# A change to a kernel

A Trainium2 kernel in raw Bass. Each change is traced through the code before it is run; then its result is given, and at the end why.

## The inputs

From the reference program:

~~~python
kernel_name = 'mk_macaron_d1_jaxref_r8_2fffa6'
~~~

The reference program's inputs, by name, type and shape:

~~~text
L0_attn_hidden_states: float32 [8, 256, 512]
L0_attn_Wq: float32 [4096, 512]
L0_attn_Wk: float32 [1024, 512]
L0_attn_Wv: float32 [1024, 512]
L0_attn_Wo: float32 [512, 4096]
L0_ffn_router_w: float32 [512, 16]
L0_ffn_router_b: float32 [16]
L0_ffn_router_bias: float32 [16]
L0_ffn_ew1: float32 [16, 512, 128]
L0_ffn_eb1: float32 [16, 128]
L0_ffn_ew2: float32 [16, 512, 128]
L0_ffn_eb2: float32 [16, 128]
L0_ffn_ew3: float32 [16, 128, 512]
L0_ffn_eb3: float32 [16, 512]
L0_ffn_sw1: float32 [512, 256]
L0_ffn_sb1: float32 [256]
L0_ffn_sw2: float32 [512, 256]
L0_ffn_sb2: float32 [256]
L0_ffn_sw3: float32 [256, 512]
L0_ffn_sb3: float32 [512]
~~~

## The kernel

This version passes the check below. Parts that the changes do not touch are left out, as marked.

~~~python
from contextlib import ExitStack
import concourse.bass as bass
from concourse import mybir
F32 = mybir.dt.float32
F32R = mybir.dt.float32r
ACT = mybir.ActivationFunctionType
ALU = mybir.AluOpType
AX_X = mybir.AxisListType.X
P = 128
BATCH, SEQ, DIM = 8, 256, 512
TOKENS = BATCH * SEQ
TILES = TOKENS // P
KT = DIM // P
CHUNK = 512
CHUNKS = TOKENS // CHUNK
CT = CHUNK // P
EXPERTS, INTER, GROUPS_R = 16, 128, 4
SLICES = EXPERTS + 2
W_UP, W_DOWN = KT * INTER, DIM
W_SLICE = 2 * W_UP + W_DOWN
RAW_SLICE = W_SLICE + 2
HEADS, KV, HD = 32, 8, 128
QPK = HEADS // KV
W_QKV = (QPK + 2) * DIM
W_O = QPK * DIM
EPS = 1e-5
RING = 4
SLOT_TILES = -(-(2 * TILES + EXPERTS - 1) // RING) * RING
TRI_AT = 3 * P + 2 * SEQ
# ... lines 30 to 33 left out
class Semaphores:
    def __init__(self, nc, ctx, tag):
        self.nc, self.ctx, self.tag, self.all = nc, ctx, tag, []
    def __call__(self, name):
        self.all.append(self.ctx.enter_context(self.nc.semaphore(name + self.tag)))
        return self.all[-1]
    def clear(self):
        with self.nc.Block() as block:
            @block.gpsimd
            def _(pool):
                for s in self.all:
                    pool.sem_clear(s)
def each(eng, count, body):
# ... lines 47 to 53 stand in the diff
    stats = ctx.enter_context(nc.sbuf_tensor(f"stats{tag}", [P, TILES, 6], F32))
# ... lines 55 to 70 stand in the diff
                dve.bn_aggr(mean_var[:, t, :], stats[:, t, :]).then_inc(aggr_done, 1)
# ... lines 72 to 88 stand in the diff
            act.wait_ge(aggr_done, TILES)
            act.activation(std[:], mean_var[:, :, 1], ACT.Sqrt, bias=eps[:, 0:1]).then_inc(std_done, 1)
            def two_tiles(pair):
# ... lines 92 to 131 stand in the diff
    pos, half_gate, tile_expert = routed
    n = TILES * EXPERTS
    G3 = (P, TILES, GROUPS_R)
    E3 = (P, TILES, EXPERTS)
    three = "p (t e) -> p t e"
    def sb(name, shape, dt=F32):
        return ctx.enter_context(nc.sbuf_tensor(name + tag, shape, dt))
    lg, ex, sc, eq, cand, one2 = (sb(x, [P, TILES, EXPERTS]) for x in ("lg", "ex", "sc", "eq", "cand", "one2"))
    ms, picks, one = ex, eq, [lg, one2]
    chosen = sb("chosen", [P, TILES + 1, EXPERTS])
    gmax, geq, gcand, keep1, keep2, gleft, pen = (
        sb(x, [P, TILES, GROUPS_R]) for x in ("gmax", "geq", "gcand", "keep1", "keep2", "gleft", "pen"))
# ... lines 144 to 148 left out
    xn = sb("xn", [P, RING, DIM])
    before = xn[:].rearrange("p r d -> p (r d)")[:, 0:SLOT_TILES * EXPERTS].rearrange("p (s e) -> p s e", e=EXPERTS)
# ... lines 151 to 156 left out
    routed_ready, xn_ready = sem("routed_ready"), sem("xn_again")
# ... lines 158 to 160 left out
    with ExitStack() as inner:
        def bank(name, shape):
            return inner.enter_context(nc.psum_tensor(name + tag, shape, F32))
# ... lines 164 to 166 left out
        block = inner.enter_context(nc.Block())
        @block.vector
        def _(dve):
# ... lines 170 to 245 left out
        def _(pool):
            def products(c):
                for j in range(2):
                    s = 2 * c + j
                    pool.wait_ge(silu_done, s + 1)
                    pool.wait_ge(lin_done, s + 1)
                    pool.tensor_tensor(prod[:, j, :], silu[:, j, :], lin[:, j, :], ALU.mult).then_inc(prod_done, 1)
            products(0)
            pool.wait_ge(filled, 16)
            for c in range(CHUNKS):
                for t in range(c * CT, (c + 1) * CT):
                    pool.wait_ge(routed_ready, 2)
                    pool.wait_ge(xn_ready, t + 1)
                    for k in range(2):
                        pool.indirect_dma_start(xslots, bass.IndirectOffsetOnAxis(ap=pos[:, k, t:t + 1], axis=0),
                                                xn[:, t % RING, :], None).then_inc(sent[t % RING], 16)
                if c + 1 < CHUNKS:
                    products(c + 1)
            for i in range(RING):
                pool.wait_ge(sent[i], 32 * (TILES // RING))
        @block.scalar
        def _(act):
            act.wait_ge(shifted, 1)
            act.activation(ex[:], lg[:], ACT.Exp).then_inc(exped, 1)
            act.wait_ge(shared_in, 48)
            for c in range(CHUNKS):
                for j in range(2):
                    s = 2 * c + j
                    act.wait_ge(up1_done, s + 1)
                    if c:
                        act.wait_ge(prod_done, s - 1)
                    act.activation(silu[:, j, :], up1[j][:], ACT.Silu, bias=shared_b[:, j, 0:1]).then_inc(silu_done, 1)
                    act.wait_ge(up2_done, s + 1)
                    if c:
                        act.wait_ge(y_done, c * CT)
                    act.activation(lin[:, j, :], up2[:], ACT.Identity, bias=shared_b[:, j, 1:2]).then_inc(lin_done, 1)
        @block.tensor
        def _(pe):
# ... lines 284 to 312 left out
            for t in range(TILES):
                last = pe.matmul(logits[:, (t + 1) * EXPERTS:n + EXPERTS].rearrange(three, e=EXPERTS), ones_row[:],
# ... lines 315 to 319 left out
            for c in range(CHUNKS):
# ... lines 321 to 324 left out
                for i in range(CT):
                    last = pe.transpose(logits[0:EXPERTS, i * P:(i + 1) * P], picks[:, c * CT + i, :], ident[:])
                last.then_inc(gates_turned, 1)
                down(c)
def run_experts(nc, ctx, sem, pool_sem, tag, ident, W, w_in, b12, b12_in, tile_expert, xslots, yslots):
    def sb(name, shape, dt=F32):
        return ctx.enter_context(nc.sbuf_tensor(name + tag, shape, dt))
    xg, xgt = sb("xg", [P, RING, DIM]), sb("xgt", [P, 2, KT, P])
    act_in, silu, h, ht, yo = sb("act_in", [P, 2, 2 * INTER]), sb("silu_e", [P, 2, INTER]), sb("h", [P, 2, INTER]), sb("ht", [P, 2, P]), sb("yo", [P, RING, DIM])
    x_in = [sem(f"slots_in{i}_") for i in range(RING)]
    y_out = [pool_sem(f"slots_out{i}_") for i in range(RING)]
    turned, xt_copied, upped, biased, silued, multiplied, h_turned, h_copied, downed, y_copied = (
        sem("e_" + x) for x in "turned xt_copied upped biased silued multiplied h_turned h_copied downed y_copied".split())
    with ExitStack() as inner:
        def bank(name, width):
            return [inner.enter_context(nc.psum_tensor(f"{name}{i}{tag}", [P, CHUNK], F32))[:, 0:width] for i in range(2)]
        xt_bank = [b.rearrange("p (k n) -> p k n", k=KT) for b in bank("xtb", DIM)]
        up_bank, ht_bank, y_bank = bank("upb", 2 * INTER), bank("htb", P), bank("yb", DIM)
        block = inner.enter_context(nc.Block())
# ... lines 344 to 349 left out
        def _(sp):
            def step(j, r):
                if not (isinstance(j, int) and j < RING):
                    sp.wait_ge(turned, j - RING + 1)
                sp.dma_start(xg[:, r, :], xslots[bass.ds(j * P, P), :]).then_inc(x_in[r], 16)
            rounds(sp, step)
        @block.gpsimd
        def _(pool):
            def step(j, r):
                pool.wait_ge(y_copied, j + 1)
                pool.dma_start(yslots[bass.ds(j * P, P), :], yo[:, r, :]).then_inc(y_out[r], 16)
            rounds(pool, step)
            for r in range(RING):
                pool.wait_ge(y_out[r], 16 * (SLOT_TILES // RING))
        @block.tensor
        def _(pe):
            def turn(j, r):
                pe.wait_ge(x_in[r], 16 * (j // RING + 1) if isinstance(j, int) else 16 * (j // RING) + 16)
                if not (isinstance(j, int) and j < 2):
                    pe.wait_ge(xt_copied, j - 1)
                for k in range(KT):
                    last = pe.transpose(xt_bank[r % 2][:, k, :], xg[:, r, k * P:(k + 1) * P], ident[:])
                last.then_inc(turned, 1)
            def up(j, b):
                e = pe.value_load(tile_expert[0:1, bass.ds(j, 1)], min_val=0, max_val=EXPERTS - 1)
                pe.wait_ge(xt_copied, j + 1)
                if not (isinstance(j, int) and j < 2):
                    pe.wait_ge(biased, j - 1)
                for k in range(KT):
# ... lines 379 to 404 stand in the diff
            def silu_of(j, b):
                act.wait_ge(biased, j + 1)
                if not (isinstance(j, int) and j < 2):
                    act.wait_ge(multiplied, j - 1)
                act.activation(silu[:, b, :], act_in[:, b, 0:INTER], ACT.Silu).then_inc(silued, 1)
            def copy_out(j, r):
                act.wait_ge(downed, j + 1)
                if not (isinstance(j, int) and j < RING):
                    act.wait_ge(y_out[r], 16 * (j // RING))
                act.activation(yo[:, r, :], y_bank[r % 2], ACT.Copy).then_inc(y_copied, 1)
            def step(j, r):
                act.wait_ge(turned, j + 1)
                if not (isinstance(j, int) and j < 2):
                    act.wait_ge(upped, j - 1)
                act.activation(xgt[:, r % 2, :, :], xt_bank[r % 2], ACT.Copy).then_inc(xt_copied, 1)
                if not (isinstance(j, int) and j < 1):
                    silu_of(j - 1, (r + 1) % 2)
                if not (isinstance(j, int) and j < 2):
                    copy_out(j - 2, (r - 2) % RING)
            rounds(act, step)
            silu_of(SLOT_TILES - 1, 1)
            copy_out(SLOT_TILES - 2, RING - 2)
            copy_out(SLOT_TILES - 1, RING - 1)
        @block.vector
        def _(dve):
            def hidden(j, b):
                e = dve.value_load(tile_expert[0:1, bass.ds(j, 1)], min_val=0, max_val=EXPERTS - 1)
                dve.wait_ge(upped, j + 1)
                if not (isinstance(j, int) and j < 2):
                    dve.wait_ge(multiplied, j - 1)
                dve.tensor_tensor(act_in[:, b, :], up_bank[b], b12[:, e, :], ALU.add).then_inc(biased, 1)
                dve.wait_ge(silued, j + 1)
                dve.wait_ge(biased, j + 1)
                if not (isinstance(j, int) and j < 2):
                    dve.wait_ge(h_turned, j - 1)
                dve.tensor_tensor(h[:, b, :], silu[:, b, :], act_in[:, b, INTER:2 * INTER], ALU.mult).then_inc(multiplied, 1)
            def copy_turned(j, b):
                dve.wait_ge(h_turned, j + 1)
                if not (isinstance(j, int) and j < 2):
# ... lines 444 to 457 stand in the diff
    landed = [pool_sem(f"landed{i}_") for i in range(RING)]
    first_added, added, stored = sem("first_added"), sem("both_added"), sem("stored")
    with nc.Block() as block:
        @block.gpsimd
        def _(pool):
            for t in range(TILES):
                if t >= RING:
                    pool.wait_ge(added, t - RING + 1)
                for k in range(2):
                    pool.indirect_dma_start(got[:, t % RING, k, :], None, yslots,
                                            bass.IndirectOffsetOnAxis(ap=pos[:, k, t:t + 1], axis=0)).then_inc(landed[t % RING], 16)
        @block.vector
        def _(dve):
            def add(t, k, done):
                dve.scalar_tensor_tensor(X[:, t, :], got[:, t % RING, k, :], half_gate[:, k, t:t + 1], X[:, t, :],
                                         ALU.mult, ALU.add).then_inc(done, 1)
            for t in range(TILES):
                dve.wait_ge(landed[t % RING], 32 * (t // RING + 1))
                add(t, 0, first_added)
                dve.wait_ge(first_added, t + 1)
                add(t, 1, added)
        @block.sync
        def _(sp):
            if out_dram is not None:
                for t in range(TILES):
# ... lines 483 to 507 stand in the diff
    NCH = KV * CHUNKS
    scale = float(HD) ** -0.5
    H = HD // 2
    with ExitStack() as inner:
        def bank(name, shape):
            return inner.enter_context(nc.psum_tensor(name, shape, F32))
# ... lines 514 to 528 stand in the diff
                sp.wait_ge(o_low, QPK * g)
                sp.dma_start(raw_o[:], a_dram[g, :, W_QKV:W_QKV + W_O]).then_inc(raw_o_in, 16)
        @block.tensor
        def _(pe):
            def project(n, g, c, i):
# ... lines 534 to 539 stand in the diff
                    for m, (a, b) in enumerate(PARTS):
                        last = pe.matmul(proj[i % 2][:], Wqkv[a][:, i * DIM + k * P:i * DIM + (k + 1) * P],
                                         XT[b][:, k, bass.ds(c * CHUNK, CHUNK)],
                                         start=(k == 0 and m == 0), stop=(k == KT - 1 and m == 2))
                last.then_inc(proj_done, 1)
            def out_proj(n, g, t):
                pe.wait_ge(o_low, QPK * g + QPK)
                pe.wait_ge(ol_done, CT * n + t + 1)
                pe.wait_ge(added, CT * n + max(t - 1, 0))
                for h in range(QPK):
                    for m, (a, b) in enumerate(PARTS):
                        last = pe.matmul(yo[t % 2][:], heads_out[a][:, h, t * P:(t + 1) * P], Wo[b][:, h * DIM:(h + 1) * DIM],
                                         start=(h == 0 and m == 0), stop=(h == QPK - 1 and m == 2))
                last.then_inc(wo_done, 1)
            def turn_v(n):
                pe.wait_ge(vt_copied, n + 1)
                pe.wait_ge(pt_copied, CT * n)
                for t in range(CT):
                    last = pe.transpose(turn[:, t, :], v_turned[:, t * P:(t + 1) * P], ident[:])
                last.then_inc(v_back, 1)
            def scores(n, u):
                pe.wait_ge(rope_add, ROPES * (n + 1))
                pe.wait_ge(masked, CT * n + max(u - 1, 0))
                key_tile = u ^ 1
                for h in range(QPK):
                    last = pe.matmul(score[u % 2][:, h, :], qk[:, 1 + h, u * P:(u + 1) * P],
                                     qk[:, 0, key_tile * P:(key_tile + 1) * P], start=True, stop=True)
                last.then_inc(scored, 1)
            def turn_probs(n, u):
# ... lines 569 to 583 stand in the diff
                    project(n, g, c, i)
                if before:
                    out_proj(*before, 0)
                turn_v(n)
                scores(n, 0)
# ... lines 589 to 592 left out
                turn_probs(n, 0)
                scores(n, 2)
                turn_probs(n, 1)
                scores(n, 3)
                mix(n, 0)
                mix(n, 1)
# ... lines 599 to 606 stand in the diff
                chunk(n, n // CHUNKS, n % CHUNKS, (n - 1, (n - 1) // CHUNKS))
            for t in range(CT):
                out_proj(NCH - 1, KV - 1, t)
        def by_head(eng, body, split_qkv, split_o):
            for i in range(PROJ):
                split_qkv(0, i)
            def head(g, last):
                body(g * CHUNKS, lambda u: None)
                for h in range(QPK):
                    split_o(g, h)
                with eng.Fori(1, CHUNKS - 1) as c:
# ... lines 618 to 626 left out
        def _(act):
# ... lines 628 to 636 left out
            def body(n, after):
                for r in range(ROPES):
                    act.wait_ge(proj_done, PROJ * n + r + 1)
                    act.wait_ge(rope_add, ROPES * n + max(r - 1, 0))
                    act.activation(swapped[0:H, r % 2, :], proj[r % 2][H:HD, :], ACT.Copy)
                    act.activation(swapped[H:HD, r % 2, :], proj[r % 2][0:H, :], ACT.Copy).then_inc(swap_done, 1)
                act.wait_ge(proj_done, PROJ * (n + 1))
                act.wait_ge(v_back, n)
                act.activation(v_turned[:], proj[1][:], ACT.Copy).then_inc(vt_copied, 1)
                act.wait_ge(v_back, n + 1)
                act.wait_ge(pv_done, CT * n)
                act.activation(v[:], turn[:], ACT.Copy).then_inc(v_copied, 1)
                def exp(u):
                    act.wait_ge(sub_done, CT * n + u + 1)
                    act.activation(probs[:, u % 2, :, :], probs[:, u % 2, :, :], ACT.Exp, scale=scale).then_inc(exp_done, 1)
# ... lines 652 to 661 stand in the diff
                copy_turned(1)
                high(0)
                after(0)
                exp(2)
# ... lines 666 to 674 stand in the diff
        @block.gpsimd
        def _(pool):
            def split_qkv(g, i):
                pool.wait_ge(qkv_high, PROJ * g + i + 1)
                cols = slice(i * DIM, (i + 1) * DIM)
                pool.tensor_tensor(Wqkv[1][:, cols], raw_qkv[:, cols], Wqkv[0][:, cols].bitcast(F32), ALU.subtract).then_inc(qkv_low, 1)
            def split_o(g, h):
                pool.wait_ge(o_high, QPK * g + h + 1)
                cols = slice(h * DIM, (h + 1) * DIM)
                pool.tensor_tensor(Wo[1][:, cols], raw_o[:, cols], Wo[0][:, cols].bitcast(F32), ALU.subtract).then_inc(o_low, 1)
            def body(n, after):
                for r in range(ROPES):
                    pool.wait_ge(swap_done, ROPES * n + r + 1)
# ... lines 688 to 690 left out
                def subtract(u):
                    pool.wait_ge(max_done, CT * n + u + 1)
                    pool.tensor_tensor(probs[:, u % 2, :, :], probs[:, u % 2, :, :], bc(row_max[:, u % 2, :], (P, QPK, P)),
                                       ALU.subtract).then_inc(sub_done, 1)
                def divide(u):
                    pool.wait_ge(inv_done, CT * n + u + 1)
                    pool.tensor_tensor(probs[:, u % 2, :, :], probs[:, u % 2, :, :], bc(row_inv[:, u % 2, :], (P, QPK, P)),
                                       ALU.mult).then_inc(p_ready, 1)
                subtract(0)
                subtract(1)
                divide(0)
                divide(1)
                after(0)
# ... lines 704 to 711 stand in the diff
        @block.vector
        def _(dve):
            def multiply(n, r):
                dve.wait_ge(swap_done, ROPES * n + r + 1)
                dve.wait_ge(rope_add, ROPES * n + max(r - 1, 0))
                dve.tensor_tensor(straight[:, r % 2, :].rearrange("p (b s) -> p b s", s=SEQ),
                                  proj[r % 2][:].rearrange("p (b s) -> p b s", s=SEQ),
                                  rotary[:, 0, :].unsqueeze(1).to_broadcast([P, CHUNK // SEQ, SEQ]), ALU.mult).then_inc(rope_mul, 1)
            def add_halves(n, r):
                dve.wait_ge(rope_sin, ROPES * n + r + 1)
                dve.wait_ge(rope_mul, ROPES * n + r + 1)
                dve.wait_ge(scored, CT * n)
                dve.tensor_tensor(qk[:, r, :], straight[:, r % 2, :], swapped[:, r % 2, :], ALU.add).then_inc(rope_add, 1)
            def mask_and_max(n, u):
                dve.wait_ge(scored, CT * n + u + 1)
                dve.wait_ge(p_turned, CT * n + max(u - 1, 0))
                dve.tensor_tensor(probs[:, u % 2, :, :], score[u % 2][:],
                                  masks[:, u % 2, :].unsqueeze(1).to_broadcast([P, QPK, P]), ALU.add).then_inc(masked, 1)
                dve.wait_ge(masked, CT * n + u + 1)
                dve.wait_ge(sub_done, CT * n + max(u - 1, 0))
                dve.tensor_reduce(row_max[:, u % 2, :], probs[:, u % 2, :, :], AX_X, ALU.max).then_inc(max_done, 1)
            def inverse_sum(n, u):
                dve.wait_ge(exp_done, CT * n + u + 1)
                dve.tensor_reduce(row_sum[:, u % 2, :], probs[:, u % 2, :, :], AX_X, ALU.add).then_inc(sum_done, 1)
                dve.wait_ge(sum_done, CT * n + u + 1)
                dve.wait_ge(p_ready, CT * n + max(u - 1, 0))
# ... lines 738 to 744 stand in the diff
                dve.tensor_tensor(X[:, c * CT + t, :], yo[t % 2][:], X[:, c * CT + t, :], ALU.add).then_inc(added, 1)
            def chunk(n, before):
                for r in range(ROPES):
                    multiply(n, r)
                    if r:
# ... lines 750 to 774 left out
            for t in range(CT):
                add_out(NCH - 1, CHUNKS - 1, t)
def macaron_block(nc, x, w_ffn, b12_dram, b3_dram, router_dram, rows_dram, w_attn, consts_dram, out):
    x_v = x.rearrange("(t p) d -> p t d", p=P)
    out_v = out.rearrange("(t p) d -> p t d", p=P)
    xslots = nc.dram_tensor("xslots", [SLOT_TILES * P, DIM], F32, kind="Internal").ap()
    yslots = nc.dram_tensor("yslots", [SLOT_TILES * P, DIM], F32, kind="Internal").ap()
    with ExitStack() as ctx:
        def sb(name, shape, dt=F32):
            return ctx.enter_context(nc.sbuf_tensor(name, shape, dt))
# ... lines 785 to 791 stand in the diff
                pool_sem = Semaphores(nc, ctx, tag)
                def sb(name, shape, dt=F32, ctx=own):
                    return ctx.enter_context(nc.sbuf_tensor(name + tag, shape, dt))
                W = sb("w_experts", [P, EXPERTS, W_SLICE])
# ... lines 796 to 802 stand in the diff
                    shared_w, shared_b = sb("shared_w", [P, 2, W_SLICE], ctx=early), sb("shared_b", [P, 2, 2], ctx=early)
                    b3, tri = sb("b3", [P, DIM], ctx=early), sb("tri", [P, P], ctx=early)
                    router_w, rows = sb("router_w", [P, KT, EXPERTS], ctx=early), sb("rows", [P, 3, EXPERTS], ctx=early)
# ... lines 806 to 827 stand in the diff
                        if first:
                            sp.wait_ge(zeroed, 1)
                            sp.dma_start(xslots.rearrange("(j p) d -> p j d", p=P),
# ... lines 831 to 847 stand in the diff
                with ExitStack() as late:
                    b12 = sb("b12", [P, EXPERTS, 2 * INTER], ctx=late)
                    with nc.Block() as block:
                        @block.sync
                        def _(sp):
                            sp.dma_start(b12[:], b12_dram.partition_broadcast(P)).then_inc(b12_in, 16)
                    run_experts(nc, late, sem, pool_sem, tag, ident, W, w_in, b12, b12_in, tile_expert, xslots, yslots)
                with ExitStack() as late:
                    combine(nc, late, sem, pool_sem, tag, X, pos, half_gate, yslots, out_v if last else None)
                if not last:
                    sem.clear()
# ... lines 859 to 871 stand in the diff
    import numpy as _np
    import concourse.bacc as _bacc
    from concourse import mybir as _mybir
    from concourse.bass_utils import run_bass_kernel_spmd as _run
    a = {k.replace("L0_", ""): _np.asarray(v) for k, v in inputs.items()}
    def up(w):
        return w.reshape(len(w), KT, P, -1).transpose(0, 2, 1, 3).reshape(len(w), P, -1)
    def halves(w):
# ... lines 880 to 890 left out
    b3 = _np.concatenate([a["ffn_eb3"], a["ffn_sb3"][None]])
    router = a["ffn_router_w"].reshape(KT, P, EXPERTS).transpose(1, 0, 2)
    rows = _np.stack([a["ffn_router_b"], a["ffn_router_bias"], _np.arange(EXPERTS, dtype=_np.float32) - 64.0])
    w_o = a["attn_Wo"].reshape(DIM, KV, QPK, HD).transpose(1, 3, 2, 0).reshape(KV, P, W_O)
    w_attn = _np.concatenate([heads(a["attn_Wk"], KV), heads(a["attn_Wq"], HEADS), heads(a["attn_Wv"], KV), w_o], axis=2)
# ... lines 896 to 901 left out
    tri = _np.triu(_np.ones((P, P), _np.float32), 1)
    tile_index = _np.tile(_np.arange(SLOT_TILES, dtype=_np.float32), (P, 1))
# ... lines 904 to 915 left out
~~~

## The check

Each version is built for the chip and then run in the instruction-level simulator with its race detector on. The run must end, and the outputs must be finite and agree with the reference within bounds. A version can fail by a data race, a semaphore race, a deadlock, NaN or inf, wrong values, a read of memory that it has not written, or a refusal by the build. The simulator fills memory that was never written with NaN and refuses most reads of bytes that still belong to an earlier tile.

## Change 1, to the kernel above

~~~diff
--- before.py
+++ after.py
@@ -47,7 +47,8 @@
     body(0)
     with eng.Fori(1, count) as i:
         body(i)
-def normalise(nc, ctx, sem, tag, X, XT, ident, work, moments, router_w=None, logits=None, start=None):
+def normalise(nc, ctx, sem, tag, X, XT, ident, work, moments, start, router_w=None, logits=None,
+              router_in=None, x_in=None, ident_in=None, zeros=None):
     mean_var, rstd = moments
     xn, xt = work
     split = len(XT) == 2
@@ -55,16 +56,20 @@
     std = ctx.enter_context(nc.sbuf_tensor(f"std{tag}", [P, TILES], F32))
     eps = ctx.enter_context(nc.sbuf_tensor(f"eps{tag}", [P, 1], F32))
     stats_done, aggr_done, std_done, rstd_done = sem("stats_done"), sem("aggr_done"), sem("std_done"), sem("rstd_done")
-    xn_ready, turned, xt_ready, high_ready, low_ready = (
-        sem("xn_ready"), sem("turned"), sem("xt_ready"), sem("high_ready"), sem("low_ready"))
+    xn_ready, turned, high_ready, second_ready = (
+        sem("xn_ready"), sem("turned"), sem("high_ready"), sem("second_ready"))
     eps_set, routed = sem("eps_set"), sem("routed")
     with ExitStack() as inner:
         bank = [inner.enter_context(nc.psum_tensor(f"turn{i}{tag}", [P, KT, P], F32)) for i in range(2)]
         block = inner.enter_context(nc.Block())
+        def is_first(t):
+            return isinstance(t, int) and t == 0
         @block.vector
         def _(dve):
             dve.memset(eps[:], EPS).then_inc(eps_set, 1)
             for t in range(TILES):
+                if x_in is not None and t % CT == 0:
+                    dve.wait_ge(x_in[t // CT], 16)
                 dve.bn_stats(stats[:, t, :], X[:, t, :]).then_inc(stats_done, 1)
             for t in range(TILES):
                 dve.wait_ge(stats_done, t + 1)
@@ -72,17 +77,30 @@
             dve.wait_ge(std_done, 1)
             dve.reciprocal(rstd[:], std[:]).then_inc(rstd_done, 1)
             dve.wait_ge(rstd_done, 1)
+            def second(t):
+                for b in range(2):
+                    cols = bass.ds((t + b) * P, P)
+                    dve.wait_ge(high_ready, t + b + 1)
+                    if split:
+                        dve.tensor_tensor(XT[1][:, :, cols], bank[b][:], XT[0][:, :, cols].bitcast(F32),
+                                          ALU.subtract).then_inc(second_ready, 1)
+                    else:
+                        dve.wait_ge(routed, t)
+                        dve.tensor_copy(xt[:, b, :].rearrange("p (k n) -> p k n", k=KT), XT[0][:, :, cols]).then_inc(second_ready, 1)
             def two_tiles(pair):
                 t = pair * 2
                 for b in range(2):
                     dve.wait_ge(turned, t)
                     dve.tensor_scalar(xn[:, b, :], X[:, t + b, :], mean_var[:, t + b, 0:1], rstd[:, bass.ds(t + b, 1)],
                                       ALU.subtract, ALU.mult).then_inc(xn_ready, 1)
-                for b in range(2 if split else 0):
-                    dve.wait_ge(high_ready, t + b + 1)
-                    dve.tensor_tensor(XT[1][:, :, bass.ds((t + b) * P, P)], xt[:, b, :].rearrange("p (k n) -> p k n", k=KT),
-                                      XT[0][:, :, bass.ds((t + b) * P, P)].bitcast(F32), ALU.subtract).then_inc(low_ready, 1)
+                if not is_first(t):
+                    second(t - 2)
             each(dve, TILES // 2, two_tiles)
+            second(TILES - 2)
+        if zeros is not None:
+            @block.gpsimd
+            def _(pool):
+                pool.memset(zeros[0][:], 0.0).then_inc(zeros[1], 1)
         @block.scalar
         def _(act):
             act.wait_ge(eps_set, 1)
@@ -92,40 +110,36 @@
                 t = pair * 2
                 for b in range(2):
                     act.wait_ge(turned, t + b + 1)
-                    act.wait_ge(low_ready if split else high_ready, t)
-                    if router_w is not None:
-                        act.wait_ge(routed, t)
-                    act.activation(xt[:, b, :], bank[b][:].rearrange("p k n -> p (k n)"), ACT.Copy).then_inc(xt_ready, 1)
+                    act.activation(XT[0][:, :, bass.ds((t + b) * P, P)], bank[b][:], ACT.Copy).then_inc(high_ready, 1)
             each(act, TILES // 2, two_tiles)
         if start:
             block.sync(start)
-        @block.gpsimd
-        def _(pool):
-            def two_tiles(pair):
-                t = pair * 2
-                for b in range(2):
-                    pool.wait_ge(xt_ready, t + b + 1)
-                    pool.tensor_copy(XT[0][:, :, bass.ds((t + b) * P, P)],
-                                     xt[:, b, :].rearrange("p (k n) -> p k n", k=KT)).then_inc(high_ready, 1)
-            each(pool, TILES // 2, two_tiles)
         @block.tensor
         def _(pe):
+            def route(t):
+                for b in range(2):
+                    pe.wait_ge(second_ready, t + b + 1)
+                    for k in range(KT):
+                        last = pe.matmul(logits[:, bass.ds((t + b) * EXPERTS, EXPERTS)], xt[:, b, k * P:(k + 1) * P],
+                                         router_w[:, k, :], start=(k == 0), stop=(k == KT - 1))
+                    last.then_inc(routed, 1)
             def two_tiles(pair):
                 t = pair * 2
                 for b in range(2):
                     pe.wait_ge(xn_ready, t + b + 1)
-                    pe.wait_ge(xt_ready, t)
+                    pe.wait_ge(second_ready if split else high_ready, t)
                     for k in range(KT):
                         last = pe.transpose(bank[b][:, k, :], xn[:, b, k * P:(k + 1) * P], ident[:])
                     last.then_inc(turned, 1)
-                if router_w is not None:
-                    for b in range(2):
-                        pe.wait_ge(xt_ready, t + b + 1)
-                        for k in range(KT):
-                            last = pe.matmul(logits[:, bass.ds((t + b) * EXPERTS, EXPERTS)], xt[:, b, k * P:(k + 1) * P],
-                                             router_w[:, k, :], start=(k == 0), stop=(k == KT - 1))
-                        last.then_inc(routed, 1)
+                if router_w is not None and not is_first(t):
+                    route(t - 2)
+            if ident_in is not None:
+                pe.wait_ge(ident_in, 16)
+            if router_w is not None:
+                pe.wait_ge(router_in, 16)
             each(pe, TILES // 2, two_tiles)
+            if router_w is not None:
+                route(TILES - 2)
 def route_and_share(nc, ctx, sem, pool_sem, tag, X, XT, moments, logits, rows, tri, tile_index, ident, weights, routed, xslots, shared_in, filled):
     mean_var, rstd = moments
     shared_w, shared_b, b3 = weights
@@ -379,26 +393,31 @@
                     last = pe.matmul(up_bank[b], xgt[:, b, k, :], W[:, e, 2 * k * INTER:2 * (k + 1) * INTER],
                                      start=(k == 0), stop=(k == KT - 1))
                 last.then_inc(upped, 1)
+            def turn_hidden(j, b):
+                pe.wait_ge(multiplied, j + 1)
+                if not (isinstance(j, int) and j < 2):
+                    pe.wait_ge(h_copied, j - 1)
+                pe.transpose(ht_bank[b], h[:, b, :], ident[:]).then_inc(h_turned, 1)
             def down(j, b):
                 e = pe.value_load(tile_expert[0:1, bass.ds(j, 1)], min_val=0, max_val=EXPERTS - 1)
-                pe.wait_ge(multiplied, j + 1)
-                if not (isinstance(j, int) and j < 2):
-                    pe.wait_ge(h_copied, j - 1)
-                pe.transpose(ht_bank[b], h[:, b, :], ident[:]).then_inc(h_turned, 1)
                 pe.wait_ge(h_copied, j + 1)
                 if not (isinstance(j, int) and j < 2):
                     pe.wait_ge(y_copied, j - 1)
                 pe.matmul(y_bank[b], ht[:, b, :], W[:, e, 2 * W_UP:W_SLICE], start=True, stop=True).then_inc(downed, 1)
             def step(j, r):
                 turn(j, r)
+                if not (isinstance(j, int) and j < 2):
+                    turn_hidden(j - 2, r % 2)
                 if not (isinstance(j, int) and j < 1):
                     up(j - 1, (r + 1) % 2)
                 if not (isinstance(j, int) and j < 2):
                     down(j - 2, r % 2)
             pe.wait_ge(w_in, 16 * EXPERTS)
             rounds(pe, step)
+            turn_hidden(SLOT_TILES - 2, 0)
             up(SLOT_TILES - 1, 1)
             down(SLOT_TILES - 2, 0)
+            turn_hidden(SLOT_TILES - 1, 1)
             down(SLOT_TILES - 1, 1)
         @block.scalar
         def _(act):
@@ -444,14 +463,14 @@
                     dve.wait_ge(downed, j - 1)
                 dve.tensor_copy(ht[:, b, :], ht_bank[b]).then_inc(h_copied, 1)
             def step(j, r):
+                if not (isinstance(j, int) and j < 2):
+                    copy_turned(j - 2, r % 2)
                 if not (isinstance(j, int) and j < 1):
                     hidden(j - 1, (r + 1) % 2)
-                if not (isinstance(j, int) and j < 2):
-                    copy_turned(j - 2, r % 2)
             dve.wait_ge(b12_in, 16)
             rounds(dve, step)
+            copy_turned(SLOT_TILES - 2, 0)
             hidden(SLOT_TILES - 1, 1)
-            copy_turned(SLOT_TILES - 2, 0)
             copy_turned(SLOT_TILES - 1, 1)
 def combine(nc, ctx, sem, pool_sem, tag, X, pos, half_gate, yslots, out_dram):
     got = ctx.enter_context(nc.sbuf_tensor("got" + tag, [P, RING, 2, DIM], F32))
@@ -483,25 +502,24 @@
                     sp.wait_ge(added, t + 1)
                     sp.dma_start(out_dram[:, t, :], X[:, t, :]).then_inc(stored, 16)
                 sp.wait_ge(stored, 16 * TILES)
-def attention(nc, ctx, sem, X, XT, ident, a_dram, consts_dram):
+def attention(nc, ctx, sem, X, XT, ident, a_dram, loads, loaded):
     def sb(name, shape, dt=F32):
         return ctx.enter_context(nc.sbuf_tensor(name, shape, dt))
-    raw_qkv, raw_o = sb("raw_qkv", [P, W_QKV]), sb("raw_o", [P, W_O])
     Wqkv = [sb("wqkv_high", [P, W_QKV], F32R), sb("wqkv_low", [P, W_QKV], F32R)]
     Wo = [sb("wo_high", [P, W_O], F32R), sb("wo_low", [P, W_O], F32R)]
-    rotary = sb("rotary", [P, 2, SEQ])
-    masks = sb("masks", [P, 2, P])
     swapped, straight = sb("swapped", [P, 2, CHUNK]), sb("straight", [P, 2, CHUNK])
     qk = sb("qk", [P, QPK + 1, CHUNK])
     v_turned, v = sb("v_turned", [P, CHUNK]), sb("v", [P, CT, HD])
     probs, probs_t = sb("probs", [P, 2, QPK, P]), sb("probs_t", [P, 2, QPK * P])
     row_max, row_sum, row_inv = sb("row_max", [P, 2, QPK]), sb("row_sum", [P, 2, QPK]), sb("row_inv", [P, 2, QPK])
     heads_out = [sb("heads_high", [P, QPK, CHUNK], F32R), sb("heads_low", [P, QPK, CHUNK], F32R)]
-    names = ("consts_in raw_qkv_in raw_o_in qkv_high qkv_low o_high o_low proj_done swap_done rope_mul rope_sin rope_add "
+    raw_qkv, raw_o, rotary, masks = loads
+    raw_qkv_in, raw_o_in, consts_in = loaded
+    names = ("qkv_high qkv_low o_high o_low proj_done swap_done rope_mul rope_sin rope_add "
              "vt_copied v_turned_back v_copied scored masked max_done sub_done exp_done sum_done inv_done p_ready "
              "p_turned pt_copied pv_done oh_done ol_done wo_done added").split()
     s = {name: sem("a_" + name) for name in names}
-    (consts_in, raw_qkv_in, raw_o_in, qkv_high, qkv_low, o_high, o_low, proj_done, swap_done, rope_mul, rope_sin, rope_add,
+    (qkv_high, qkv_low, o_high, o_low, proj_done, swap_done, rope_mul, rope_sin, rope_add,
      vt_copied, v_back, v_copied, scored, masked, max_done, sub_done, exp_done, sum_done, inv_done, p_ready,
      p_turned, pt_copied, pv_done, oh_done, ol_done, wo_done, added) = [s[x] for x in names]
     ROPES, PROJ = QPK + 1, QPK + 2
@@ -514,15 +532,15 @@
         proj = [bank(f"proj{i}", [P, CHUNK]) for i in range(2)]
         score = [bank(f"score{i}", [P, QPK, P]) for i in range(2)]
         turn = bank("turn", [P, CT, P])
-        pv = bank("pv", [P, QPK, P])
+        pv = bank("pv", [P, QPK * P])
         yo = [bank(f"yo{i}", [P, DIM]) for i in range(2)]
+        def mix_bank(u):
+            return (pv if u % 2 == 0 else proj[1])[:]
+        def turn_bank(u):
+            return (score[0] if u == 3 else turn)[:]
         block = inner.enter_context(nc.Block())
         @block.sync
         def _(sp):
-            sp.dma_start(raw_qkv[:], a_dram[0, :, 0:W_QKV]).then_inc(raw_qkv_in, 16)
-            sp.dma_start(rotary[:], consts_dram[:, P:P + 2 * SEQ].rearrange("p (a b) -> p a b", a=2)).then_inc(consts_in, 16)
-            sp.dma_start(masks[:], consts_dram[:, P + 2 * SEQ:2 * SEQ + 3 * P].rearrange("p (a b) -> p a b", a=2)).then_inc(consts_in, 16)
-            sp.dma_start(raw_o[:], a_dram[0, :, W_QKV:W_QKV + W_O]).then_inc(raw_o_in, 16)
             with sp.Fori(1, KV) as g:
                 sp.wait_ge(qkv_low, PROJ * g)
                 sp.dma_start(raw_qkv[:], a_dram[g, :, 0:W_QKV]).then_inc(raw_qkv_in, 16)
@@ -534,6 +552,7 @@
                 pe.wait_ge(qkv_low, PROJ * g + i + 1)
                 if i == 1:
                     pe.wait_ge(vt_copied, n)
+                    pe.wait_ge(ol_done, CT * n)
                 else:
                     pe.wait_ge(rope_mul, ROPES * n + max(i - 1, 0))
                 for k in range(KT):
@@ -569,15 +588,17 @@
                 pe.wait_ge(p_ready, CT * n + u + 1)
                 if u == 0:
                     pe.wait_ge(v_copied, n + 1)
+                elif u == 3:
+                    pe.wait_ge(masked, CT * n + 3)
                 else:
                     pe.wait_ge(pt_copied, CT * n + u)
                 for h in range(QPK):
-                    last = pe.transpose(turn[:, h, :], probs[:, u % 2, h, :], ident[:])
+                    last = pe.transpose(turn_bank(u)[:, h, :], probs[:, u % 2, h, :], ident[:])
                 last.then_inc(p_turned, 1)
             def mix(n, u):
                 pe.wait_ge(pt_copied, CT * n + u + 1)
-                pe.wait_ge(ol_done, CT * n + u)
-                pe.matmul(pv[:].rearrange("p h q -> p (h q)"), v[:, u ^ 1, :], probs_t[:, u % 2, :],
+                pe.wait_ge(ol_done, CT * n + max(u - 1, 0))
+                pe.matmul(mix_bank(u), v[:, u ^ 1, :], probs_t[:, u % 2, :],
                           start=True, stop=True).then_inc(pv_done, 1)
             def chunk(n, g, c, before):
                 for i in range(PROJ):
@@ -599,8 +620,8 @@
                 if before:
                     out_proj(*before, 3)
                 turn_probs(n, 2)
+                turn_probs(n, 3)
                 mix(n, 2)
-                turn_probs(n, 3)
                 mix(n, 3)
             chunk(0, 0, 0, None)
             with pe.Fori(1, NCH) as n:
@@ -652,10 +673,10 @@
                 def copy_turned(u):
                     act.wait_ge(p_turned, CT * n + u + 1)
                     act.wait_ge(pv_done, CT * n + max(u - 1, 0))
-                    act.activation(probs_t[:, u % 2, :], turn[:].rearrange("p h q -> p (h q)"), ACT.Copy).then_inc(pt_copied, 1)
+                    act.activation(probs_t[:, u % 2, :], turn_bank(u).rearrange("p h q -> p (h q)"), ACT.Copy).then_inc(pt_copied, 1)
                 def high(u):
                     act.wait_ge(pv_done, CT * n + u + 1)
-                    act.activation(heads_out[0][:, :, u * P:(u + 1) * P], pv[:], ACT.Copy).then_inc(oh_done, 1)
+                    act.activation(heads_out[0][:, :, u * P:(u + 1) * P], mix_bank(u).rearrange("p (h q) -> p h q", h=QPK), ACT.Copy).then_inc(oh_done, 1)
                 exp(0)
                 exp(1)
                 copy_turned(0)
@@ -666,9 +687,9 @@
                 high(1)
                 exp(3)
                 copy_turned(2)
+                copy_turned(3)
                 after(1)
                 high(2)
-                copy_turned(3)
                 after(2)
                 high(3)
             by_head(act, body, split_qkv, split_o)
@@ -704,8 +725,8 @@
                 subtract(2)
                 subtract(3)
                 divide(2)
+                divide(3)
                 after(1)
-                divide(3)
                 after(2)
             pool.wait_ge(consts_in, 32)
             by_head(pool, body, split_qkv, split_o)
@@ -738,7 +759,7 @@
                 dve.reciprocal(row_inv[:, u % 2, :], row_sum[:, u % 2, :]).then_inc(inv_done, 1)
             def low(n, u):
                 dve.wait_ge(oh_done, CT * n + u + 1)
-                dve.tensor_tensor(heads_out[1][:, :, u * P:(u + 1) * P], pv[:],
+                dve.tensor_tensor(heads_out[1][:, :, u * P:(u + 1) * P], mix_bank(u).rearrange("p (h q) -> p h q", h=QPK),
                                   heads_out[0][:, :, u * P:(u + 1) * P].bitcast(F32), ALU.subtract).then_inc(ol_done, 1)
             def add_out(n, c, t):
                 dve.wait_ge(wo_done, CT * n + t + 1)
@@ -785,7 +806,8 @@
         X = sb("X", [P, TILES, DIM])
         ident = sb("ident", [P, P])
         filled = ctx.enter_context(nc.semaphore("filled"))
-        x_in, ident_in = ctx.enter_context(nc.semaphore("x_in")), ctx.enter_context(nc.semaphore("ident_in"))
+        x_in = [ctx.enter_context(nc.semaphore(f"x_in{c}")) for c in range(CHUNKS)]
+        ident_in = ctx.enter_context(nc.semaphore("ident_in"))
         def ffn(tag, first, last):
             with ExitStack() as own:
                 sem = Semaphores(nc, own, tag)
@@ -796,7 +818,7 @@
                 pos = sb("pos", [P, 2, TILES], mybir.dt.uint32)
                 half_gate = sb("half_gate", [P, 2, TILES])
                 tile_expert = sb("tile_expert", [P, SLOT_TILES], mybir.dt.int32)
-                zeroed = sem("zeroed")
+                zeroed, router_in = sem("zeroed"), sem("router_in")
                 params_in, shared_in, w_in, b12_in = sem("params_in"), sem("shared_in"), sem("w_in"), sem("b12_in")
                 with ExitStack() as early:
                     XT = sb("xt", [P, KT, TOKENS], ctx=early)
@@ -806,22 +828,16 @@
                     tile_index = sb("tile_index", [P, SLOT_TILES], ctx=early)
                     logits = early.enter_context(nc.psum_tensor("logits" + tag, [P, CHUNK], F32))
                     moments = sb("mean_var", [P, TILES, 2], ctx=early), sb("rstd", [P, TILES], ctx=early)
-                    with nc.Block() as block:
-                        @block.sync
-                        def _(sp):
-                            if first:
-                                for c in range(CHUNKS):
-                                    sp.dma_start(X[:, c * CT:(c + 1) * CT, :], x_v[:, c * CT:(c + 1) * CT, :]).then_inc(x_in, 16)
-                                sp.dma_start(ident[:], consts_dram[:, 0:P]).then_inc(ident_in, 16)
-                                sp.wait_ge(x_in, 16 * CHUNKS)
-                                sp.wait_ge(ident_in, 16)
-                            sp.dma_start(router_w[:], router_dram).then_inc(params_in, 16)
-                            sp.dma_start(rows[:], rows_dram.partition_broadcast(P)).then_inc(params_in, 16)
-                            sp.dma_start(b3[0:EXPERTS + 1, :], b3_dram).then_inc(params_in, 16)
-                            sp.dma_start(tri[:], consts_dram[:, TRI_AT:TRI_AT + P]).then_inc(params_in, 16)
-                            sp.dma_start(tile_index[:], consts_dram[:, TRI_AT + P:TRI_AT + P + SLOT_TILES]).then_inc(params_in, 16)
-                            sp.wait_ge(params_in, 16 * 5)
                     def start(sp):
+                        if first:
+                            for c in range(CHUNKS):
+                                sp.dma_start(X[:, c * CT:(c + 1) * CT, :], x_v[:, c * CT:(c + 1) * CT, :]).then_inc(x_in[c], 16)
+                            sp.dma_start(ident[:], consts_dram[:, 0:P]).then_inc(ident_in, 16)
+                        sp.dma_start(router_w[:], router_dram).then_inc(router_in, 16)
+                        sp.dma_start(rows[:], rows_dram.partition_broadcast(P)).then_inc(params_in, 16)
+                        sp.dma_start(b3[0:EXPERTS + 1, :], b3_dram).then_inc(params_in, 16)
+                        sp.dma_start(tri[:], consts_dram[:, TRI_AT:TRI_AT + P]).then_inc(params_in, 16)
+                        sp.dma_start(tile_index[:], consts_dram[:, TRI_AT + P:TRI_AT + P + SLOT_TILES]).then_inc(params_in, 16)
                         for j in range(2):
                             sp.dma_start(shared_w[:, j, :], w_ffn[EXPERTS + j, :, 0:W_SLICE]).then_inc(shared_in, 16)
                         sp.dma_start(shared_b[:], w_ffn[EXPERTS:SLICES, :, W_SLICE:RAW_SLICE].rearrange("j p b -> p j b")).then_inc(shared_in, 16)
@@ -831,17 +847,15 @@
                                          zeros[:].unsqueeze(1).to_broadcast([P, SLOT_TILES, DIM])).then_inc(filled, 16)
                         for e in range(EXPERTS):
                             sp.dma_start(W[:, e, :], w_ffn[e, :, 0:W_SLICE]).then_inc(w_in, 16)
+                        sp.wait_ge(params_in, 64)
                         if first:
                             sp.wait_ge(filled, 16)
                     with ExitStack() as turning:
                         work = [sb(x, [P, 2, CHUNK], ctx=turning) for x in ("n_xn", "n_xt")]
                         if first:
                             zeros = sb("zeros", [P, DIM], ctx=turning)
-                            with nc.Block() as block:
-                                @block.vector
-                                def _(dve):
-                                    dve.memset(zeros[:], 0.0).then_inc(zeroed, 1)
-                        normalise(nc, turning, sem, tag, X, [XT], ident, work, moments, router_w, logits, start)
+                        normalise(nc, turning, sem, tag, X, [XT], ident, work, moments, start, router_w, logits,
+                                  router_in, x_in if first else None, ident_in if first else None, (zeros, zeroed) if first else None)
                     with ExitStack() as routing:
                         route_and_share(nc, routing, sem, pool_sem, tag, X, XT, moments, logits, rows, tri, tile_index, ident,
                                         (shared_w, shared_b, b3), (pos, half_gate, tile_expert), xslots, shared_in, filled)
@@ -859,13 +873,23 @@
         ffn("_f1", True, False)
         with ExitStack() as own:
             sem = Semaphores(nc, own, "_a")
-            XT = [own.enter_context(nc.sbuf_tensor(x, [P, KT, TOKENS], F32R)) for x in ("xt_high", "xt_low")]
+            def sb(name, shape, dt=F32, ctx=own):
+                return ctx.enter_context(nc.sbuf_tensor(name, shape, dt))
+            XT = [sb("xt_high", [P, KT, TOKENS], F32R), sb("xt_low", [P, KT, TOKENS], F32R)]
+            raw_qkv, raw_o = sb("raw_qkv", [P, W_QKV]), sb("raw_o", [P, W_O])
+            rotary, masks = sb("rotary", [P, 2, SEQ]), sb("masks", [P, 2, P])
+            raw_qkv_in, raw_o_in, consts_in = sem("raw_qkv_in"), sem("raw_o_in"), sem("consts_in")
+            def start(sp):
+                halves = "p (a b) -> p a b"
+                sp.dma_start(raw_qkv[:], w_attn[0, :, 0:W_QKV]).then_inc(raw_qkv_in, 16)
+                sp.dma_start(raw_o[:], w_attn[0, :, W_QKV:W_QKV + W_O]).then_inc(raw_o_in, 16)
+                sp.dma_start(rotary[:], consts_dram[:, P:P + 2 * SEQ].rearrange(halves, a=2)).then_inc(consts_in, 16)
+                sp.dma_start(masks[:], consts_dram[:, P + 2 * SEQ:2 * SEQ + 3 * P].rearrange(halves, a=2)).then_inc(consts_in, 16)
             with ExitStack() as turning:
-                work = [turning.enter_context(nc.sbuf_tensor(x, [P, 2, CHUNK], F32)) for x in ("a_xn", "a_xt")]
-                moments = [turning.enter_context(nc.sbuf_tensor(x, shape, F32))
-                           for x, shape in (("a_mean_var", [P, TILES, 2]), ("a_rstd", [P, TILES]))]
-                normalise(nc, turning, sem, "_a", X, XT, ident, work, moments)
-            attention(nc, own, sem, X, XT, ident, w_attn, consts_dram)
+                xn = sb("a_xn", [P, 2, CHUNK], ctx=turning)
+                moments = sb("a_mean_var", [P, TILES, 2], ctx=turning), sb("a_rstd", [P, TILES], ctx=turning)
+                normalise(nc, turning, sem, "_a", X, XT, ident, (xn, None), moments, start)
+            attention(nc, own, sem, X, XT, ident, w_attn, (raw_qkv, raw_o, rotary, masks), (raw_qkv_in, raw_o_in, consts_in))
             sem.clear()
         ffn("_f2", False, True)
 def kernel(**inputs):
~~~

### Trace

1. Hunks in order, without judgement.
- `normalise`: new signature. ACT writes `XT[0]` straight from `bank[b]`. DVE `second` writes `XT[1]` (split) or `xt`. PE `route` runs one pair late. The Pool copy loop goes and Pool gets a `zeros` memset. New waits for loads are `x_in[c]`, `ident_in` and `router_in`.
- `run_experts`: `turn_hidden` is split out of `down`, and DVE runs `copy_turned` before `hidden`.
- `attention`: first loads move out. Odd `mix` uses `proj[1]`; `turn_probs(3)` uses `score[0]`. `project(1)` gains `ol_done`. Order changes on PE, ACT and Pool.
- `macaron_block`: first load block removed, `start` extended, `x_in` becomes four semaphores, attention gets its own `start`.

2. `normalise`, split. Is `bank[b]` overwritten before DVE subtracts? Pair 0: DVE writes xn 0 and 1, PE transposes, ACT raises `high_ready` to 2. Pair 1: DVE waits `turned` 2, writes xn 2 and 3, then `second(0)` waits `high_ready` 1 and 2 and raises `second_ready` to 2. PE at t=2 has `pe.wait_ge(second_ready if split else high_ready, t)`, so it stays off the bank. At t=14 it waits 14, supplied by `second(12)` in the same DVE trip, after the xn writes. The tail `second(14)` needs `high_ready` 16. No cycle. ACT and DVE do not share a bank: DVE reads bank b after `high_ready` t+b+1, and ACT returns to it only after a new transpose.

3. Non-split. PE reuses the bank after `high_ready` t; DVE reads SBUF `XT[0]`, not the bank. `xt[b]` is rewritten after `routed` t. For `second(2)` in pair 2, `routed` 2 comes from `route(0)` in PE pair 1, which needs `second_ready` 1 and 2 from DVE pair 1. The last `second(14)` waits `routed` 14 from `route(12)` in PE trip 7, and `route(14)` then finds 16. `xn` is rewritten behind `turned` t. Each logits group is closed before the next starts.

4. Operands. The subtract has one PSUM input, `bank[b]`, and one SBUF input, which VectorE may take. ACT reads PSUM and writes F32R to SBUF. Attention passes `xt` as None, and only the non-split branch and `route` touch it; attention passes no `router_w`, so `route` does not run.

5. Removed load block: who now waits for each load? X: `dve.wait_ge(x_in[t // CT], 16)` at t=0,4,8,12, one DMA per semaphore. The Trainium skill's DMA page warns that a partial count on a shared semaphore proves nothing, and this form avoids that. `ident`: PE, 16. `router_w`: PE, 16. `rows`, `b3`, `tri`, `tile_index`: four DMAs, `sp.wait_ge(params_in, 64)`, the full sum. All sit in the normalise block, before the routing block. ffn2 passes None for X and ident, loaded long before.

6. `zeros`: Pool memset raises `zeroed` to 1, SP waits 1, the fill DMA reads it, and SP waits `filled` 16 before `turning` closes. Pool may write SBUF.

7. Experts, SLOT_TILES = 48. Trip j on PE: turn j, turn_hidden j-2, up j-1, down j-2. For j=2, `turn_hidden(0)` needs `multiplied` 1: DVE `hidden(0)` in its trip 1 needs `upped` 1 (PE trip 1) and `silued` 1 (ACT trip 1, behind `turned` 2). All are earlier. `copy_turned(0)` in DVE trip 2 needs `h_turned` 1, which PE gives before `up(1)`; `hidden(1)` then needs `upped` 2. `down(0)` needs `h_copied` 1. A middle trip j=20: `turn_hidden(18)` waits `multiplied` 19 and `h_copied` 17; `down(18)` waits `y_copied` 17, from ACT trip 18. These resolve.

8. Experts tail. After j=47, PE issues turn_hidden 46, up 47, down 46, turn_hidden 47, down 47. DVE: copy_turned 46, hidden 47, copy_turned 47. ACT: silu 47, copy_out 46, 47. Silu 47 waits `biased` 48, DVE needs `upped` 48, and PE gets there after `multiplied` 47, given in DVE trip 47. No cycle. Buffer h is guarded by `h_turned` j-1, ht by `downed` j-1, ht_bank by `h_copied` j-1. Parity (46 on 0, 47 on 1) agrees.

9. `proj[1]` as a mix bank. Last projection writer is i=5, read by ACT into `v_turned`. `turn_v` on PE waits `vt_copied` n+1 before any mix. Earlier readers at r=1,3 end before i=5, which waits `rope_mul` 5n+4. `mix(1)` waits `ol_done` 4n, `mix(2)` 4n+1, `mix(3)` 4n+2: low(1), the last reader of `proj[1]`, is counted in the last. The next chunk's i=1 waits `ol_done` 4(n+1), so low(3) is done; i=3 and i=5 follow it.

10. Can that i=1 wait deadlock? ACT `high(3)` ends its body. DVE after its chunks issues only `add_out`, so low(n,3) lies within chunk n. It therefore precedes the next chunk's ropes. Closed by that tail.

11. `score[0]` as the turn bank for u=3. Its reader is mask_and_max(2), and `pe.wait_ge(masked, CT * n + 3)` covers it. ACT reads it in `copy_turned(3)`. The next `scores(n+1,0)` waits `rope_add` 5(n+2) and `masked` 4(n+1), and `turn_v(n+1)` stands before it on PE with `pe.wait_ge(pt_copied, CT * n)`, i.e. 4n+4. Ordered. `probs_t[:, 1]` is rewritten behind `pv_done` 4n+2.

12. New order of `turn_probs(3)` before `mix(2)`. PE needs `p_ready` 4n+4, so Pool `divide(3)` and `inv_done` 4n+4, after `exp(3)`, which ACT issues ahead of `copy_turned(2)`. If DVE placed low(2) before inverse_sum(3), low(2) would wait for high(2), then mix(2), then turn_probs(3): a cycle. The DVE body order is left out, so this cannot be settled. ACT's `exp(3)` precedes `high(2)`, which suits the safe order. Pool `divide(3)` before `after(1)` matches ACT's `copy_turned(3)` before `after(1)`.

13. Attention loads. Order is raw_qkv, raw_o, rotary, masks in both tuples; `consts_in` still totals 32. The same `own` scope holds the same bytes, beside X and ident of the outer `ctx`: X 32768, ident 512, XT 65536, raw 20480, tables 3072, split weights 40960, swapped and straight 8192, qk 10240, v pair 4096, probs pair 8192, rows 96, heads 16384 = 210528, below about 212,800. The reload `sp.wait_ge(qkv_low, PROJ * g)` still orders reuse of raw_qkv. The wait of `split_qkv` on ACT for the first load is left out.

14. Weighing. Every printed access has its wait. The riskiest new access is `mix(3)` and then the next projection into `proj[1]`, closed by `pe.wait_ge(ol_done, CT * n)` and by the `max(u - 1, 0)` count. The remaining doubt is a deadlock through the unseen DVE order in step 12. The forecast is a pass.

Verdict before the run: it passes the check (chance of passing: 84 in 100).

### Result

The version passed the check.

## Why change 1 passed

A near version deadlocked:

~~~text
DeadlockException: Deadlock detected!
simulate(): machine quiescent with 12 timeline(s) still parked — deadlock:
  Core 0: PL waits for ACT, ACT waits for PE, PE waits for PL.
  The program has branches, so an instruction said to be still to come may never run.
  Core 0: PL is stuck at I-4053 (TensorTensor, kernel.py:701): a_qkv_high_a (Sem183) is 8 and must be >= 9. ACT I-3353 (Activation, kernel.py:653) would add 1, but comes 3 instructions after I-3349, where ACT is stuck; 9 more instructions would add to it.
[cut]
~~~

From that version to this one:

~~~diff
--- before.py
+++ after.py
@@ -726,6 +726,6 @@
                 subtract(3)
                 divide(2)
+                divide(3)
                 after(1)
-                divide(3)
                 after(2)
             pool.wait_ge(consts_in, 32)
~~~

PE now issues `turn_probs(n, 3)` before `mix(n, 2)`; as before, it waits there for `p_ready` of 4n+4, which only Pool's `divide(3)` completes. ACT now has `copy_turned(3)` before `after(1)`, and that copy waits for PE's `p_turned` of 4n+4. Pool must therefore reach `divide(3)` without needing anything from ACT's `after(1)`. The line `divide(3)` placed ahead of `after(1)` on Pool ensures this.

The near version kept `after(1)` first. Pool then sat in a `TensorTensor` waiting for `a_qkv_high_a` at 9, where it was 8. This is `split_qkv` with g=1, i=2, since `PROJ * g + i + 1` is 6+2+1. The increment, I-3353, comes 3 instructions after I-3349, where ACT was stuck. I-3349 is likely `copy_turned(3)`, and PE's blocked instruction likely `turn_probs(3)`: Pool waits for ACT, ACT for PE, PE for Pool. The message gives the cycle. The deciding rule comes from the code: each engine meets its waits in its own issue order, so no increment may sit behind a wait that depends on it.

The kernel before the change also had Pool's `divide(3)` after `after(1)`. There ACT's `after(1)` preceded `copy_turned(3)`, so ACT could supply `qkv_high` first.

On a chip. No chip run of this version is shown, and a pass in the simulator leaves that open.

The trace in hindsight. Step 12 decided it: it follows `turn_probs(3)` to `divide(3)` and notes that "Pool `divide(3)` before `after(1)` matches ACT's `copy_turned(3)` before `after(1)`". It does not trace the cycle that the opposite order makes through `qkv_high`, and step 14 ranks the reuse of `proj[1]` as riskier, so the real risk is only partly closed.

The pass settles, for the simulated run, the doubt about the unseen DVE order in step 12 and the unseen `split_qkv` wait in step 13. Step 10 also leaned on the left-out DVE chunk body. The byte sum in step 13 recounts to 210528.

To carry over. When a change moves a wait ahead of a block of per-head work on one engine, check on each engine in the chain that its increment does not stand behind a wait for that same block.
